# A change to a kernel

A Trainium2 kernel in Tile for eight cores. Each change is traced through the code before it is run; then its result is given, and at the end why.

## The inputs

From the reference program:

~~~python
kernel_name = 'mk_prb_d1_jaxref_r8_29ecdc'
_drawn_inputs = setup_float32
def setup_float32(seed: int=0):
    np.random.seed(seed)
    _w = jnp.asarray
    def _L0_attn_setup():
        import jax, jax.numpy as jnp
        import numpy as np
        B, T, C, H = (2, 256, 128, 16)
        D = C // H
        def _alibi_slopes(n_heads):
            return 2.0 ** (-(8.0 / n_heads) * jnp.arange(1, n_heads + 1, dtype=jnp.float32))
        key = jax.random.key(0)
        k1, k2, k3 = jax.random.split(key, 3)
        return {'x': jax.random.normal(k1, (B, T, C), dtype=jnp.float32), 'w_attn': jax.random.normal(k2, (C, 3 * C), dtype=jnp.float32) * 0.02, 'b_attn': jnp.zeros((3 * C,), dtype=jnp.float32), 'w_proj': jax.random.normal(k3, (C, C), dtype=jnp.float32) * 0.02, 'b_proj': jnp.zeros((C,), dtype=jnp.float32)}
    _L0_attn_in = _L0_attn_setup()
    def _L0_ffn_setup():
        import jax, jax.numpy as jnp
        import numpy as np
        E, H, I = (8, 128, 512)
        B, S = (4, 256)
        key = jax.random.key(0)
        k0, k1, k2, k3 = jax.random.split(key, 4)
        s = 0.02
        return {'hidden_states': jax.random.normal(k0, (B, S, H), dtype=jnp.float32), 'w1': jax.random.normal(k1, (E, H, I), dtype=jnp.float32) * s, 'b1': jnp.zeros((E, I), dtype=jnp.float32), 'w2': jax.random.normal(k2, (E, I, H), dtype=jnp.float32) * s, 'b2': jnp.zeros((E, H), dtype=jnp.float32), 'wr': jax.random.normal(k3, (H, E), dtype=jnp.float32) * s, 'br': jnp.zeros((E,), dtype=jnp.float32)}
    _L0_ffn_in = _L0_ffn_setup()
    _d = {'L0_attn_x': _L0_attn_in['x'], 'L0_attn_w_attn': _L0_attn_in['w_attn'], 'L0_attn_b_attn': _L0_attn_in['b_attn'], 'L0_attn_w_proj': _L0_attn_in['w_proj'], 'L0_attn_b_proj': _L0_attn_in['b_proj'], 'L0_ffn_w1': _L0_ffn_in['w1'], 'L0_ffn_b1': _L0_ffn_in['b1'], 'L0_ffn_w2': _L0_ffn_in['w2'], 'L0_ffn_b2': _L0_ffn_in['b2'], 'L0_ffn_wr': _L0_ffn_in['wr'], 'L0_ffn_br': _L0_ffn_in['br']}
    _x0 = _d['L0_attn_x']
    _d['L0_attn_x'] = jax.random.normal(jax.random.fold_in(jax.random.key(0), 1), (8, 512, 128), dtype=_x0.dtype)
    del _x0
    return _d
def setup_float32(seed=0):
    import zlib
    import numpy as np
    out = dict(_drawn_inputs(seed))
    spreads = {'L0_attn_b_attn': (0.0, 0.382),
     'L0_attn_b_proj': (0.0, 0.1),
     'L0_ffn_b1': (0.0, 0.631),
     'L0_ffn_b2': (0.0, 0.1),
     'L0_ffn_br': (0.0, 0.1)}
    factors = {'L0_attn_w_attn': 3.866}
    for name, (base, spread) in spreads.items():
        noise = np.random.default_rng([zlib.crc32(name.encode()), seed]).standard_normal(out[name].shape)
        drawn = base * np.exp(spread * noise) if base else spread * noise
        out[name] = jnp.asarray(drawn.astype(out[name].dtype))
    for name, factor in factors.items():
        out[name] = (out[name] * factor).astype(out[name].dtype)
    return out
def setup_inputs():
    return {k: jnp.asarray(v).astype(jnp.bfloat16) for k, v in setup_float32(0).items()}
~~~

## The kernel

This version passes the check below.

~~~python
import ml_dtypes
import numpy as np
import concourse.bass as bass
from concourse import mybir
from concourse.replica_groups import (
    PhysicalAddress,
    get_dma_mask_from_physical,
    logical_to_physical_core_id,
)
BF = mybir.dt.bfloat16
F16 = mybir.dt.float16
F32 = mybir.dt.float32
I32 = mybir.dt.int32
U32 = mybir.dt.uint32
AF = mybir.ActivationFunctionType
OP = mybir.AluOpType
AX = mybir.AxisListType
ET = mybir.EngineType
T, C, H, D = 512, 128, 16, 8
E, I = 8, 512
W = 64
ND = 7
NW = E + ND
S = NW * W
SC = float(1.0 / np.sqrt(8.0))
NF = 34
BIG = 1024.0
def input_shard_spec():
    return {"L0_attn_x": (("core_a", "core_b", "hbm"), None, None)}
def _bf(a):
    return np.asarray(a, dtype=np.float32).astype(ml_dtypes.bfloat16)
def _consts():
    p = np.arange(128)
    cb = np.zeros((128, 400), np.float32)
    cb[:, 0:128] = np.eye(128)
    cb[:, 128:256] = p[:, None] < p[None, :]
    cb[:, 256:384] = 1.0
    for h in range(H):
        lim = 71.0 - 32.0 * 2.0 ** (-(8.0 / H) * (h + 1))
        cb[8 * h : 8 * h + 8, 384 + h] = SC / lim
    cf = np.zeros((128, 144), np.float32)
    cf[:, 80:144] = (np.arange(8)[None, :] <= np.arange(8)[:, None]).reshape(1, 64)
    cf[:, 0:8] = p[:, None] + 128 * np.arange(8)[None, :]
    cf[:, 8:16] = np.arange(8)[None, :]
    cf[:, 16:24] = 64 * np.arange(8)[None, :]
    cf[:, 24:80] = np.tile(64.0 * (1 + np.arange(7)), 8)[None, :]
    pos = np.arange(T)
    r = np.arange(1, 16)
    feat = np.zeros((NF, T + 2), np.float32)
    feat[0, 0:T] = 1.0
    feat[1, 0:T] = pos - pos % 2
    feat[2, 0:T] = pos % 2
    feat[3:18, 0:T] = pos[None, :] // 32 == r[:, None]
    feat[18:33, 0:T] = -BIG * (pos[None, :] // 32 < r[:, None])
    feat[33, 0:T] = 1.0
    feat[0, T] = 1.0
    feat[33, T + 1] = 1.0
    aug = np.zeros((NF - 1, 2, 4, 4, 32), np.float32)
    for h in range(H):
        g, j = divmod(h, 4)
        s = 2.0 ** (-(8.0 / H) * (h + 1)) * np.sqrt(8.0)
        s1 = float(_bf(s))
        s2 = float(_bf(s - s1))
        s3 = float(_bf(s - s1 - s2))
        for i, v in enumerate((s1, s2, s3)):
            aug[0, 0, g, j, 8 + i] = v
            aug[0, 0, g, j, 11 + i] = v
            aug[1, 1, g, j, 8 + i] = 1.0
            aug[2, 1, g, j, 11 + i] = 1.0
        aug[1, 0, g, j, 14] = -1.0
        aug[0, 1, g, j, 14] = s1
        for i in range(15):
            aug[3 + i, 1, g, j, 15 + i] = 1.0
            aug[18 + i, 0, g, j, 15 + i] = 1.0
    es = np.zeros((8, 512), np.float32)
    for e in range(8):
        es[e, 64 * e : 64 * e + 64] = 1.0
    ft = np.einsum("rap,rt->pat", aug[1:, :, 0].reshape(NF - 2, 2, 128), feat[1 : NF - 1, 0:T])
    return _bf(cb), cf, _bf(feat), _bf(aug.reshape(NF - 1, 1024)), _bf(es), _bf(ft)
def kernel(tc, ins, outs):
    nc = tc.nc
    x = ins["L0_attn_x"]
    out = outs[0]
    cb_n, cf_n, feat_n, aug_n, es_n, ft_n = _consts()
    cb_d = nc.inline_tensor(cb_n, name="c_bf")
    cf_d = nc.inline_tensor(cf_n, name="c_f32")
    feat_d = nc.inline_tensor(feat_n, name="c_feat")
    aug_d = nc.inline_tensor(aug_n, name="c_aug")
    es_d = nc.inline_tensor(es_n, name="c_es")
    ft_d = nc.inline_tensor(ft_n.reshape(128, 1024), name="c_ft")
    mult, add, sub = OP.mult, OP.add, OP.subtract
    tri_of = lambda c: c[:, 80:144].rearrange("p (e i) -> p e i", i=8)
    with (
        tc.sbuf_pool(name="sb", bufs=1) as sb,
        tc.sbuf_pool(name="pp", bufs=8) as pp,
        tc.psum_pool(name="ps", bufs=1) as ps,
        tc.manual_schedule(engines={ET.PE, ET.Activation, ET.DVE}),
    ):
        def t(shape, dt, name):
            return sb.tile(shape, dt, name=name)
        def misc(shape, dt, name):
            return ps.tile(shape, dt, name=name, tag="misc", bufs=2)
        nc.scalar.preload_act_table_set("natural_log_exp_and_others")
        xs = t([128, 4, 128], BF, "xs")
        nc.sync.dma_start(out=xs[:], in_=x[0].rearrange("(p k) c -> p k c", k=4))
        cb = t([128, 400], BF, "cb")
        nc.scalar.dma_start(out=cb[:], in_=cb_d[:, :])
        wa = t([128, 384], BF, "wa")
        nc.sync.dma_start(out=wa[:], in_=ins["L0_attn_w_attn"][:, :])
        wr = t([128, 8], BF, "wr")
        nc.sync.dma_start(out=wr[:], in_=ins["L0_ffn_wr"][:, :])
        ident, ustr, ones = cb[:, 0:128], cb[:, 128:256], cb[:, 256:384]
        lim = cb[:, 384:400]
        wu = t([128, 512], BF, "wu")
        nc.vector.memset(wu[:].bitcast(U32), 0)
        eps = t([128, 1], F32, "eps")
        nc.vector.memset(eps[:], 1e-5)
        augl = t([128, 2, 4, 4, 32], BF, "augl")
        nc.vector.memset(augl[:].rearrange("r a g j d -> r (a g j d)").bitcast(U32), 0)
        feat = t([128, T + 2], BF, "feat")
        nc.vector.memset(feat[:].bitcast(U32), 0)
        nc.scalar.dma_start(out=feat[0:NF], in_=feat_d[:, :])
        nc.scalar.dma_start(
            out=augl[0 : NF - 1].rearrange("r a g j d -> r (a g j d)"), in_=aug_d[:, :]
        )
        ba = ins["L0_attn_b_attn"]
        nc.sync.dma_start(
            out=augl[NF - 1 : NF, :, :, :, 0:8].rearrange("r a g j d -> r (a g j) d"),
            in_=ba[0:256].rearrange("(r n d) -> r n d", r=1, d=8),
        )
        wqk = t([128, 2, 4, 4, 32], BF, "wqk")
        nc.gpsimd.memset(wqk[:].rearrange("p a g j d -> p (a g j d)").bitcast(U32), 0)
        nc.gpsimd.tensor_copy(
            out=wqk[:, :, :, :, 0:8].rearrange("p a g j d -> p (a g j) d"),
            in_=wa[:, 0:256].rearrange("p (n d) -> p n d", d=8),
        )
        bcol = t([128, 3], BF, "bcol")
        nc.sync.dma_start(out=bcol[:], in_=ba[:].rearrange("(a p) -> p a", p=128))
        v = t([128, 4, 16, 32], BF, "v")
        nc.gpsimd.memset(v[:].rearrange("p k h d -> p (k h d)").bitcast(U32), 0)
        nc.gpsimd.memset(v[:].rearrange("p k h d -> p (k h) d")[:, :, 8:9], 1.0)
        cf = t([128, 144], F32, "cf")
        nc.sync.dma_start(out=cf[:], in_=cf_d[:, :])
        iop, io8, e64 = cf[:, 0:8], cf[:, 8:16], cf[:, 16:24]
        thr = cf[:, 24:80].rearrange("p (e i) -> p e i", i=7)
        ft = t([128, 2, T], BF, "ft")
        nc.sync.dma_start(out=ft[:].rearrange("p a t -> p (a t)"), in_=ft_d[:, :])
        brb = t([128, 8], BF, "brb")
        nc.gpsimd.dma_start(out=brb[:], in_=ins["L0_ffn_br"][:].partition_broadcast(128))
        wp = t([128, 128], BF, "wp")
        nc.sync.dma_start(out=wp[:], in_=ins["L0_attn_w_proj"][:, :])
        w1s = t([128, 8, 512], BF, "w1s")
        w2s = t([128, 8, 4, 128], BF, "w2s")
        nc.sync.dma_start(out=w1s[:], in_=ins["L0_ffn_w1"].rearrange("e h i -> h e i"))
        nc.sync.dma_start(
            out=w2s[:], in_=ins["L0_ffn_w2"].rearrange("e (p k) c -> p e k c", k=4)
        )
        e8 = t([128, S], BF, "e8")
        nc.gpsimd.memset(e8[:, 0:512].bitcast(U32), 0)
        nc.gpsimd.dma_start(out=e8[0:8, 0:512], in_=es_d[:, :])
        b1s = t([128, 512], BF, "b1s")
        nc.gpsimd.memset(b1s[:].bitcast(U32), 0)
        nc.gpsimd.dma_start(out=b1s[0:8, :], in_=ins["L0_ffn_b1"][:, :])
        b2s = t([128, 128], BF, "b2s")
        nc.gpsimd.memset(b2s[:].bitcast(U32), 0)
        nc.gpsimd.dma_start(out=b2s[0:8, :], in_=ins["L0_ffn_b2"][:, :])
        bpb = t([128, 128], BF, "bpb")
        nc.gpsimd.dma_start(out=bpb[:], in_=ins["L0_attn_b_proj"][:].partition_broadcast(128))
        iot = t([128, S], F16, "iot")
        nc.gpsimd.iota(
            iot[:], pattern=[[1, S]], base=0, channel_multiplier=0,
            allow_small_or_imprecise_dtypes=True,
        )
        ones16 = t([128, 128], F16, "ones16")
        nc.gpsimd.memset(ones16[:], 1.0)
        id16 = t([128, 128], F16, "id16")
        nc.gpsimd.tensor_copy(out=id16[:], in_=ident)
        xb = t([128, 4, 128], F32, "xb")
        st = t([128, 4, 6], F32, "st")
        mv = t([128, 4, 2], F32, "mv")
        for k in range(4):
            nc.vector.bn_stats(out=st[:, k, :], in_=xs[:, k, :])
            nc.vector.bn_aggr(out=mv[:, k, :], in_=st[:, k, :])
        lnv = t([128, 4], F32, "lnv")
        rstd = t([128, 4], F32, "rstd")
        def warm(n, tag="misc"):
            wu_ps = ps.tile([128, 512], F32, name="wu_ps", tag=tag, bufs=2)
            for i in range(n):
                nc.tensor.matmul(
                    wu_ps[:], lhsT=wu[:, 0:128], rhs=wu[:], start=True, stop=True
                )
        def aug_mm(dst, a, g):
            nc.tensor.matmul(
                dst, lhsT=augl[:, a, g].rearrange("r j d -> r (j d)"), rhs=feat[:, 0:T],
                start=True, stop=False,
            )
        def w_mm(dst, a, g, rhs, start):
            nc.tensor.matmul(
                dst, lhsT=wqk[:, a, g].rearrange("p j d -> p (j d)"), rhs=rhs,
                start=start, stop=True,
            )
        bc8 = [128, 4, 8]
        m8 = t([128, 4, 8], F32, "m8")
        msk = t([128, 4, 8], BF, "msk")
        gate = t([128, 4], F32, "gate")
        ge = t([128, 4], F32, "ge")
        lg = t(bc8, F32, "lg")
        ix = t(bc8, U32, "ix")
        def route_logits():
            l1 = t(bc8, F32, "l1")
            nc.vector.tensor_tensor(
                out=l1[:], in0=mv[:, :, 0:1].to_broadcast(bc8),
                in1=rt_ps[:, 4:5, :].to_broadcast(bc8), op=mult,
            )
            nc.vector.tensor_tensor(out=l1[:], in0=rt_ps[:, 0:4, :], in1=l1[:], op=sub)
            nc.vector.tensor_tensor(
                out=l1[:], in0=l1[:], in1=rstd[:].unsqueeze(2).to_broadcast(bc8), op=mult
            )
            nc.vector.tensor_tensor(
                out=lg[:], in0=l1[:], in1=brb[:].unsqueeze(1).to_broadcast(bc8), op=add
            )
        def route_max():
            for k in range(4):
                nc.vector.max(out=m8[:, k, :], in_=lg[:, k, :])
            for k in range(4):
                nc.vector.max_index(out=ix[:, k, :], in_max=m8[:, k, :], in_values=lg[:, k, :])
        def route_mask():
            ef = t([128, 4], F32, "ef")
            nc.vector.tensor_copy(out=ef[:], in_=ix[:, :, 0])
            gt = t([128, 4], F32, "gt")
            nc.vector.tensor_tensor(out=gt[:], in0=m8[:, :, 1], in1=m8[:, :, 0], op=sub)
            nc.vector.tensor_tensor(
                out=msk[:], in0=io8.unsqueeze(1).to_broadcast(bc8),
                in1=ef[:].unsqueeze(2).to_broadcast(bc8), op=OP.is_equal,
            )
            nc.scalar.activation(out=ge[:], in_=gt[:], func=AF.Exp)
        def gates():
            nc.vector.tensor_scalar(out=ge[:], in0=ge[:], scalar1=1.0, scalar2=None, op0=add)
            nc.vector.reciprocal(out=gate[:], in_=ge[:])
        babs = t([128, 2], F32, "babs")
        limb = t([128, 16], F32, "limb")
        def bias_bound():
            nc.vector.tensor_reduce(
                out=babs[:], in_=bcol[:, 0:2].unsqueeze(2), axis=AX.X, op=OP.max,
                apply_absolute_value=True,
            )
            nc.vector.tensor_scalar(
                out=limb[:], in0=lim, scalar1=babs[:, 1:2], scalar2=None, op0=mult
            )
        warm(5, "y")
        xT_ps = misc([128, 512], BF, "xT_ps")
        for k in range(4):
            nc.tensor.transpose(xT_ps[:, k * 128 : k * 128 + 128], xs[:, k, :], ident)
        nc.scalar.activation(out=lnv[:], in_=mv[:, :, 1], func=AF.Ln, bias=eps[:])
        nc.scalar.activation(out=rstd[:], in_=lnv[:], func=AF.Exp, scale=-0.5)
        xT = t([128, 512], BF, "xT")
        nc.scalar.activation(out=xT[:], in_=xT_ps[:], func=AF.Copy)
        warm(3, "y")
        rt_ps = misc([128, 5, 8], F32, "rt_ps")
        for k in range(4):
            nc.tensor.matmul(
                rt_ps[:, k, :], lhsT=xT[:, k * 128 : k * 128 + 128], rhs=wr[:],
                start=True, stop=True,
            )
        nc.tensor.matmul(rt_ps[:, 4, :], lhsT=ones, rhs=wr[:], start=True, stop=True)
        pq0 = [ps.tile([128, 512], F32, name=f"pq0{a}", tag="sc", bufs=2) for a in range(2)]
        for a in (1, 0):
            aug_mm(pq0[a][:], a, 0)
        xn = t([128, 4, 128], BF, "xn")
        xnT = t([128, 512], BF, "xnT")
        xn_v = xnT[:].rearrange("p (a k) -> p a k", k=4)
        for h in range(2):
            xnT_ps = ps.tile([128, 2, 128], BF, name="xnT_ps", tag="y" if h else "misc", bufs=2)
            for k in (2 * h, 2 * h + 1):
                nc.vector.tensor_scalar(
                    out=xn[:, k, :], in0=xs[:, k, :], scalar1=mv[:, k, 0:1],
                    scalar2=rstd[:, k : k + 1], op0=sub, op1=mult,
                )
                nc.tensor.transpose(xnT_ps[:, k % 2, :], xn[:, k, :], ident)
            dst, src = xn_v[:, :, 2 * h : 2 * h + 2], xnT_ps[:].rearrange("p k a -> p a k")
            if h == 0:
                nc.scalar.activation(out=dst, in_=src, func=AF.Copy)
            else:
                route_logits()
                bias_bound()
                nc.vector.tensor_copy(out=dst, in_=src)
        route_max()
        ck = [ps.tile([128, 512], F32, name=f"ck{a}", tag="y", bufs=2) for a in range(2)]
        mx = [t([128, 1], F32, f"mx{a}") for a in range(2)]
        qk = t([128, 4, 2, 512], BF, "qk")
        for a in (1, 0):
            nc.tensor.matmul(
                ck[a][:], lhsT=wa[:, a * 128 : a * 128 + 128], rhs=xnT[:], start=True, stop=True
            )
            w_mm(pq0[a][:], a, 0, xnT[:], False)
            nc.scalar.activation(out=qk[:, 0, a], in_=pq0[a][:], func=AF.Copy)
            nc.vector.tensor_reduce(
                out=mx[a][:], in_=ck[a][:], axis=AX.X, op=OP.max, apply_absolute_value=True
            )
        bnr = t([128, 16], BF, "bnr")
        nc.vector.scalar_tensor_tensor(
            out=bnr[:], in0=lim, scalar=mx[1][:], in1=limb[:], op0=mult, op1=add
        )
        bnl = t([128, 1], BF, "bnl")
        nc.vector.tensor_tensor(out=bnl[:], in0=mx[0][:], in1=babs[:, 0:1], op=add)
        col_ps = misc([128, 2, 4, 2], F32, "col_ps")
        for i in range(2):
            for g in range(4):
                for a in range(2):
                    nc.tensor.matmul(
                        col_ps[:, i, g, a : a + 1],
                        lhsT=augl[:, a, g].rearrange("r j d -> r (j d)"),
                        rhs=feat[:, T + i : T + i + 1], start=True, stop=True,
                    )
        cols = t([128, 2, 4, 2], F32, "cols")
        nc.scalar.activation(out=cols[:], in_=col_ps[:], func=AF.Copy)
        route_mask()
        esc = t([128, 1], F32, "esc")
        safe = t([128, 1], F32, "safe")
        xnS = t([128, 512], BF, "xnS")
        col = t([128, 4, 2], F32, "col")
        def bound():
            bnd_ps = misc([128, 16], F32, "bnd_ps")
            nc.tensor.matmul(
                bnd_ps[:], lhsT=bnl[:].to_broadcast([128, 128]), rhs=bnr[:], start=True, stop=True
            )
            junk = t([128, 16], F32, "junk")
            nc.vector.tensor_scalar(
                out=junk[:], in0=bnd_ps[:], scalar1=1.0, scalar2=SC, op0=OP.is_le, op1=mult,
                accum_out=esc[:],
            )
            nc.vector.tensor_scalar(
                out=junk[:], in0=bnd_ps[:], scalar1=1.0, scalar2=1.0, op0=OP.is_le, op1=mult,
                accum_out=safe[:],
            )
            nc.vector.tensor_scalar(
                out=xnS[:], in0=xnT[:], scalar1=safe[:], scalar2=None, op0=mult
            )
            nc.vector.scalar_tensor_tensor(
                out=col[:], in0=cols[:, 1], scalar=safe[:], in1=cols[:, 0], op0=mult, op1=add
            )
        def values():
            vp = misc([128, 4, 128], F32, "vp")
            for k in range(4):
                nc.tensor.matmul(
                    vp[:, k, :], lhsT=xnT[:, k * 128 : k * 128 + 128], rhs=wa[:, 256:384],
                    start=True, stop=True,
                )
            nc.vector.tensor_copy(
                out=v[:, :, :, 0:8], in_=vp[:].rearrange("p k (h d) -> p k h d", d=8)
            )
        def project(g):
            for a in range(2):
                pq = misc([128, 512], F32, "pq")
                w_mm(pq[:], a, g, xnT[:] if a else xnS[:], True)
                nc.vector.scalar_tensor_tensor(
                    out=qk[:, g, a], in0=pq[:], scalar=col[:, g, a : a + 1], in1=ft[:, a],
                    op0=add, op1=add,
                )
        def proj_bias():
            bv_ps = misc([128, 128], F32, "bv_ps")
            nc.tensor.matmul(
                bv_ps[:], lhsT=bcol[:, 2:3].to_broadcast([128, 128]), rhs=wp[:],
                start=True, stop=True,
            )
            bvb = t([128, 128], F32, "bvb")
            nc.vector.tensor_tensor(out=bvb[:], in0=bv_ps[:], in1=bpb[:], op=add)
            nc.gpsimd.tensor_tensor(
                out=xb[:], in0=xs[:], in1=bvb[:].unsqueeze(1).to_broadcast([128, 4, 128]), op=add
            )
        dl = t([128, 8], F32, "dl")
        ewr = t([128, 7], F32, "ewr")
        slot = t([128, 4], F32, "slot")
        w1d = t([128, ND, 512], BF, "w1d")
        w2d = t([128, ND, 512], BF, "w2d")
        rkt = t([128, 5, 8], F32, "rkt")
        def ranks():
            rk = misc([128, 5, 8], F32, "rk")
            nc.tensor.matmul(
                rk[:, 0:4, :], lhsT=ustr, rhs=msk[:], start=True, stop=False, skip_group_check=True
            )
            for k in range(4):
                nc.tensor.matmul(
                    rk[:, k + 1 : 5, :], lhsT=ones,
                    rhs=msk[:, k : k + 1, :].to_broadcast([128, 4 - k, 8]),
                    start=False, stop=(k == 3), skip_group_check=True,
                )
            nc.vector.tensor_copy(out=rkt[:], in_=rk[:])
        def windows():
            cmp = t([128, 8, 7], F32, "cmp")
            nc.vector.tensor_tensor(
                out=cmp[:], in0=rkt[:, 4, :].unsqueeze(2).to_broadcast([128, 8, 7]), in1=thr,
                op=OP.is_gt,
            )
            wend = t([128, 8], F32, "wend")
            ext = t([128, 8], F32, "ext")
            nc.vector.tensor_reduce(out=ext[:], in_=cmp[:], axis=AX.X, op=add)
            cum = t([128, 8, 8], F32, "cum")
            nc.vector.tensor_tensor(
                out=cum[:], in0=ext[:].unsqueeze(1).to_broadcast([128, 8, 8]), in1=tri_of(cf),
                op=mult,
            )
            nc.vector.tensor_reduce(out=wend[:], in_=cum[:], axis=AX.X, op=add)
            ew = t([128, 7, 8], F32, "ew")
            nc.vector.tensor_tensor(
                out=ew[:], in0=wend[:].unsqueeze(1).to_broadcast([128, 7, 8]),
                in1=io8[:, 0:7].unsqueeze(2).to_broadcast([128, 7, 8]), op=OP.is_le,
            )
            nc.vector.tensor_reduce(out=ewr[:], in_=ew[:], axis=AX.X, op=add)
            nc.vector.tensor_scalar(
                out=ewr[:], in0=ewr[:], scalar1=7.0, scalar2=None, op0=OP.min
            )
            ewi = t([128, 7], I32, "ewi")
            nc.vector.tensor_copy(out=ewi[:], in_=ewr[:])
            _, regs = nc.values_load_multi_w_load_instructions(
                ewi[0:1, :], engines=[ET.SP], min_val=0, max_val=7,
                skip_runtime_bounds_check_because="clamped to 0..7 above",
            )
            for w in range(ND):
                nc.sync.dma_start(
                    out=w1d[:, w, :],
                    in_=ins["L0_ffn_w1"][bass.ds(regs[w], 1), :, :].rearrange("e h i -> h (e i)"),
                )
                nc.sync.dma_start(
                    out=w2d[:, w, :],
                    in_=ins["L0_ffn_w2"][bass.ds(regs[w], 1), :, :].rearrange(
                        "e (p k) c -> p (e k c)", k=4
                    ),
                )
            nc.vector.tensor_tensor(out=dl[:], in0=wend[:], in1=ext[:], op=sub)
            nc.vector.tensor_scalar(
                out=dl[:], in0=dl[:], scalar1=64.0, scalar2=448.0, op0=mult, op1=add
            )
            nc.vector.tensor_tensor(out=dl[:], in0=dl[:], in1=e64, op=sub)
            sel = t(bc8, F32, "sel")
            nc.vector.tensor_scalar(
                out=sel[:], in0=rkt[:, 0:4, :], scalar1=64.0, scalar2=None, op0=OP.is_ge
            )
            nc.vector.tensor_tensor(
                out=sel[:], in0=sel[:], in1=dl[:].unsqueeze(1).to_broadcast(bc8), op=mult
            )
            nc.vector.tensor_tensor(
                out=sel[:], in0=sel[:], in1=e64.unsqueeze(1).to_broadcast(bc8), op=add
            )
            nc.vector.tensor_tensor(out=sel[:], in0=rkt[:, 0:4, :], in1=sel[:], op=add)
            nc.vector.tensor_tensor(out=sel[:], in0=sel[:], in1=msk[:], op=mult)
            nc.vector.tensor_reduce(out=slot[:], in_=sel[:], axis=AX.X, op=add)
        def dyn_onehot():
            nc.vector.tensor_scalar(
                out=e8[:, 512:S].rearrange("e (w s) -> e w s", s=64),
                in0=ewr[:].unsqueeze(2).to_broadcast([128, 7, 64]),
                scalar1=iop[:, 0:1], scalar2=None, op0=OP.is_equal,
            )
        pm = t([128, 4, S], BF, "pm")
        dg = t([128, 4, 128], F16, "dg")
        slb = t([128, 512], F16, "slb")
        ptm = t([128, 8, 512], BF, "ptm")
        xg = t([128, S], BF, "xg")
        mT = t([128, 512], BF, "mT")
        def gather_matrix(i):
            lo, hi = ((0, 512), (512, S))[i]
            for k in range(4):
                nc.vector.tensor_scalar(
                    out=pm[:, k, lo:hi], in0=iot[:, lo:hi], scalar1=slot[:, k : k + 1],
                    scalar2=None, op0=OP.is_equal,
                )
        def gather(i):
            lo, hi = ((0, 512), (512, S))[i]
            xg_ps = misc([128, 512], F32, "xg_ps")
            for k in range(4):
                nc.tensor.matmul(
                    xg_ps[:, 0 : hi - lo], lhsT=xn[:, k, :], rhs=pm[:, k, lo:hi],
                    start=(k == 0), stop=(k == 3),
                )
            nc.vector.tensor_copy(out=xg[:, lo:hi], in_=xg_ps[:, 0 : hi - lo])
        def slot_diag():
            for k in range(4):
                nc.vector.tensor_scalar(
                    out=dg[:, k, :], in0=id16[:], scalar1=slot[:, k : k + 1], scalar2=None, op0=mult
                )
        def slots_bc():
            sl_ps = misc([128, 512], F32, "sl_ps")
            nc.tensor.matmul(
                sl_ps[:], lhsT=ones16[:], rhs=dg[:].rearrange("p k c -> p (k c)"),
                start=True, stop=True,
            )
            nc.vector.tensor_copy(out=slb[:], in_=sl_ps[:])
        def scatter_matrix(js):
            for j in js:
                nc.vector.tensor_scalar(
                    out=ptm[:, j, :], in0=slb[:], scalar1=iop[:, j : j + 1], scalar2=None,
                    op0=OP.is_equal,
                )
        def mask_T():
            m_ps = misc([128, 512], BF, "m_ps")
            for k in range(4):
                nc.tensor.transpose(m_ps[0:8, k * 128 : k * 128 + 128], msk[:, k, :], ident)
            nc.vector.memset(mT[:].bitcast(U32), 0)
            nc.vector.tensor_copy(out=mT[0:8, :], in_=m_ps[0:8, :])
        hs = t([128, NW, 4, 64], BF, "hs")
        y2 = t([128, 8, 128], BF, "y2")
        def w1c(w, k):
            src = w1s[:, w, :] if w < E else w1d[:, w - E, :]
            return src[:, k::4]
        def w2c(w, k):
            return w2s[:, w, k, :] if w < E else w2d[:, w - E, k * 128 : k * 128 + 128]
        def up(h_ps, w0, nw):
            per = 512 // (nw * 64)
            for k in range(4):
                nc.tensor.matmul(
                    h_ps[:, k, 0:nw, :], lhsT=b1s[:, k::4],
                    rhs=e8[:, w0 * 64 : (w0 + nw) * 64].rearrange("e (w s) -> e w s", s=64),
                    start=(k % per == 0), stop=False, skip_group_check=True,
                )
            for w in range(w0, w0 + nw):
                for k in range(4):
                    nc.tensor.matmul(
                        h_ps[:, k, w - w0, :], lhsT=w1c(w, k), rhs=xg[:, w * 64 : w * 64 + 64],
                        start=False, stop=True, skip_group_check=True,
                    )
        def act(h_ps, w0, nw):
            nc.scalar.activation(
                out=hs[:, w0 : w0 + nw].rearrange("p w k s -> p k w s"),
                in_=h_ps[:, :, 0:nw, :], func=AF.Gelu,
            )
        def down(w0, nw, tag):
            y2p = ps.tile([128, 2, 128], F32, name="y2p", tag=tag, bufs=2)
            for w in range(w0, w0 + nw, 2):
                for k in range(4):
                    for o, ww in ((0, w), (64, w + 1)):
                        if ww < w0 + nw:
                            nc.tensor.matmul(
                                y2p[o : o + 64, (w - w0) // 2, :], lhsT=hs[:, ww, k, :],
                                rhs=w2c(ww, k), start=(k == 0), stop=(k == 3),
                                skip_group_check=True,
                            )
            j0 = w0 // 2
            if nw % 2 == 0:
                nc.vector.tensor_copy(
                    out=y2[:, j0 : j0 + nw // 2, :], in_=y2p[:, 0 : nw // 2, :]
                )
            else:
                if nw > 1:
                    nc.vector.tensor_copy(
                        out=y2[:, j0 : j0 + nw // 2, :], in_=y2p[:, 0 : nw // 2, :]
                    )
                nc.vector.tensor_copy(
                    out=y2[0:64, j0 + nw // 2, :], in_=y2p[0:64, nw // 2, :]
                )
        yt = t([128, 4, 512], BF, "yt")
        yn = t([128, 4, 4, 4, 8], BF, "yn")
        kbs_of = ((0,), (1,), (2, 3))
        def scores(u):
            g, r = divmod(u, 6)
            kbs, jp = kbs_of[r // 2], r % 2
            n = sum((4 - kb) * 128 for kb in kbs)
            s_ps = ps.tile([128, 2, 512], F32, name="s_ps", tag="sc", bufs=2)
            col = 0
            for kb in kbs:
                nn = (4 - kb) * 128
                for i in range(2):
                    o = 32 * (2 * jp + i)
                    nc.tensor.matmul(
                        s_ps[:, i, col : col + nn],
                        lhsT=qk[o : o + 30, g, 1, kb * 128 : kb * 128 + 128],
                        rhs=qk[o : o + 30, g, 0, kb * 128 : 512],
                        start=True, stop=True,
                    )
                col += nn
            if u == 0:
                bound()
            p = pp.tile([128, 2, 512], BF, name="p")
            nc.scalar.activation(
                out=p[:, :, 0:n], in_=s_ps[:, :, 0:n], func=AF.Exp,
                scale=esc[:] if g == 0 else SC,
            )
            if len(kbs) == 1:
                nc.gpsimd.affine_select(
                    out=p[:, :, 0:128], in_=p[:, :, 0:128], pattern=[[0, 2], [1, 128]],
                    compare_op=OP.is_ge, fill=0.0, base=0, channel_multiplier=-1,
                )
            else:
                for c in (0, 256):
                    nc.gpsimd.affine_select(
                        out=p[:, :, c : c + 128], in_=p[:, :, c : c + 128],
                        pattern=[[0, 2], [1, 128]],
                        compare_op=OP.is_ge, fill=0.0, base=0, channel_multiplier=-1,
                    )
            return p
        def pv(n, pts, yp):
            g, r = divmod(n, 3)
            col = 0
            for kb in kbs_of[r]:
                nn = (4 - kb) * 128
                for j in range(4):
                    nc.tensor.matmul(
                        yp[32 * j : 32 * j + 32, kb * 128 : 512],
                        lhsT=v[:, kb, 4 * g + j, :],
                        rhs=pts[j // 2][:, j % 2, col : col + nn],
                        start=(kb == 0), stop=(kb == 3), skip_group_check=True,
                    )
                col += nn
        def unload(g, yp):
            nc.vector.tensor_copy(out=yt[:, g, :], in_=yp[:])
        def normalize(g):
            yq = ps.tile([128, 4, 4, 32], BF, name="yq", tag="y" if g == 3 else "misc", bufs=2)
            for k in range(4):
                nc.tensor.transpose(
                    yq[:, k].rearrange("p j d -> p (j d)"), yt[:, g, k * 128 : k * 128 + 128], ident
                )
            rec = t([128, 4, 4, 1], F32, f"rec{g}")
            nc.vector.reciprocal(out=rec[:], in_=yq[:, :, :, 8:9])
            nc.vector.tensor_tensor(
                out=yn[:, :, g], in0=yq[:, :, :, 0:8],
                in1=rec[:].to_broadcast([128, 4, 4, 8]), op=mult,
            )
        hA = []
        def early_up(i):
            h = misc([128, 4, 2, 64], F32, "hA")
            up(h, 2 * i, 2)
            hA.append(h)
        fill = {
            (0, 1): [values, ranks, lambda: warm(3)],
            (1, 0): [lambda: project(1)],
            (1, 1): [lambda: warm(2), windows, gates],
            (2, 1): [lambda: pv_of((0, 1)), proj_bias, lambda: warm(1)],
            (3, 1): [lambda: project(2), lambda: gather_matrix(0), slot_diag],
            (4, 1): [lambda: pv_of((2, 3))],
            (5, 1): [slots_bc, lambda: gather(0), lambda: gather_matrix(1)],
            (6, 1): [lambda: pv_of((4, 5))],
            (7, 1): [lambda: project(3), lambda: normalize(0), lambda: scatter_matrix(range(0, 2))],
            (8, 1): [lambda: pv_of((6, 7)), lambda: scatter_matrix(range(2, 4))],
            (9, 1): [lambda: gather(1), lambda: normalize(1), mask_T, dyn_onehot],
            (10, 1): [lambda: pv_of((8, 9)), lambda: scatter_matrix(range(4, 8))],
            (11, 0): [lambda: early_up(0)],
            (11, 1): [lambda: normalize(2), lambda: early_up(1)],
        }
        pts, acc = {}, None
        def pv_of(ns):
            nonlocal acc
            for n in ns:
                g, r = divmod(n, 3)
                if r == 0:
                    acc = ps.tile([128, 512], F32, name="yp", tag="y", bufs=2)
                pv(n, pts.pop(n), acc)
                if r == 2:
                    unload(g, acc)
        for n in range(12):
            pair = []
            for i in range(2):
                pair.append(scores(2 * n + i))
                pts[n] = pair
                for f in fill.get((n, i), ()):
                    f()
        act(hA[0], 0, 2)
        act(hA[1], 2, 2)
        def up_act(w0, nw):
            h = ps.tile([128, 4, 4, 64], F32, name="h_ps", tag="sc", bufs=2)
            up(h, w0, nw)
            act(h, w0, nw)
        def up_act2(w0, nw, tag):
            h = ps.tile([128, 4, 2, 64], F32, name="hA", tag=tag, bufs=2)
            up(h, w0, nw)
            act(h, w0, nw)
        up_act(4, 4)
        pv_of((10, 11))
        up_act(8, 4)
        down(0, 4, "misc")
        normalize(3)
        up_act2(12, 2, "y")
        down(4, 4, "misc")
        up_act2(14, 1, "y")
        yT_ps = misc([128, 512], BF, "yT_ps")
        for k in range(4):
            nc.tensor.transpose(
                yT_ps[:, k * 128 : k * 128 + 128], yn[:, k].rearrange("p g j d -> p (g j d)"), ident
            )
        yT = t([128, 512], BF, "yT")
        nc.vector.tensor_copy(out=yT[:], in_=yT_ps[:])
        mo = ps.tile([128, 4, 128], F32, name="mo", tag="sc", bufs=2)
        for k in range(4):
            nc.tensor.matmul(
                mo[:, k, :], lhsT=mT[:, k * 128 : k * 128 + 128], rhs=b2s[:],
                start=(k == 0), stop=False, skip_group_check=True,
            )
        def scatter(js):
            for k in range(4):
                for j in js:
                    np_ = 128 if j < 7 else 64
                    nc.tensor.matmul(
                        mo[:, k, :], lhsT=ptm[0:np_, j, k * 128 : k * 128 + 128],
                        rhs=y2[0:np_, j, :], start=False, stop=(j == 7), skip_group_check=True,
                    )
        scatter((0, 1))
        down(8, 4, "misc")
        pr = ps.tile([128, 4, 128], F32, name="pr", tag="y", bufs=2)
        for k in range(4):
            nc.tensor.matmul(pr[:, k, :], lhsT=yT[:, k::4], rhs=wp[:], start=True, stop=True)
        xa = t([128, 4, 128], F32, "xa")
        nc.vector.tensor_tensor(out=xa[:], in0=pr[:], in1=xb[:], op=add)
        scatter((2, 3))
        down(12, 3, "misc")
        scatter((4, 5))
        scatter((6, 7))
        mine = t([128, 4, 128], BF, "mine")
        for k in range(4):
            nc.vector.scalar_tensor_tensor(
                out=mine[:, k, :], in0=mo[:, k, :], scalar=gate[:, k : k + 1], in1=xa[:, k, :],
                op0=mult, op1=add,
            )
        every = t([128, 8, 512], BF, "every")
        nc.gpsimd.memset(every[:].rearrange("p r f -> p (r f)").bitcast(U32), 0)
        with tc.collective(replica_groups=[list(range(8))], shared_outs=[every[:]], sems=2) as cc:
            for arm in tc.SwitchCoreId([ET.Pool]):
                base = arm.logical - arm.logical % 8
                phys = [logical_to_physical_core_id(base + r, arm.node_id_4) for r in range(8)]
                root = PhysicalAddress.from_phys(phys[0])
                rank = arm.logical % 8
                for i in range(2):
                    cc.remote_dma(
                        every[:, rank, i * 256 : i * 256 + 256],
                        mine[:, 2 * i : 2 * i + 2].rearrange("p k c -> p (k c)"),
                        remote_sem=cc.sems[i], pid=root.pnc, routing_id=root.rid,
                        dma_engine_mask=get_dma_mask_from_physical(phys[rank], phys[0]),
                    )
                if rank == 0:
                    total = sum(
                        get_dma_mask_from_physical(q, phys[0]).bit_count() for q in phys
                    )
                    for i in range(2):
                        cc.wait_inc(cc.sems[i], total, acquire=[every[:, :, i * 256 : i * 256 + 256]])
        ov = out[:, :, :].rearrange("b (p k) c -> p b (k c)", k=4)
        for i in range(2):
            nc.sync.dma_start(
                out=ov[:, :, i * 256 : i * 256 + 256], in_=every[:, :, i * 256 : i * 256 + 256]
            )
~~~

## The check

Each version is built for the chip and then run in the instruction-level simulator with its race detector on. The run must end, and the outputs must be finite and agree with the reference within bounds. A version can fail by a data race, a semaphore race, a deadlock, NaN or inf, wrong values, a read of memory that it has not written, or a refusal by the build. The simulator fills memory that was never written with NaN and refuses most reads of bytes that still belong to an earlier tile. Tile gives a tile its slot at its first write; tiles of one tag take their slots in the order in which the code first writes them, while other ready work may be reordered; a deadlock over slots is found when the kernel is built. The race detector takes semaphore waits and drains, with what follows from them, as order. Queue order serves between TensorE's matmuls and transposes, except in the row-tile case below; on another engine it does not order a compute instruction's write after an earlier compute instruction's read, whatever the distance. It also counts as data races, when nothing orders them, two engines on one PSUM bank and 32-partition quadrant, reads included; two matmuls from different row tiles of one tiling mode into one bank and quadrant; and two Pool instructions in which different Q7 cores both read or both write the same 16 partitions, the cores being counted from each operand's start partition. A wait on an engine's compute instruction covers its earlier compute instructions. Most reads of SBUF or PSUM bytes last written under another tensor's name are refused, padding included.

## Change 1, to the kernel above

~~~diff
--- before.py
+++ after.py
@@ -176,10 +176,17 @@
         id16 = t([128, 128], F16, "id16")
         nc.gpsimd.tensor_copy(out=id16[:], in_=ident)
         xb = t([128, 4, 128], F32, "xb")
+        band = t([128, 896], F32, "band")
+        nc.gpsimd.memset(band[:], 0.0)
+        nc.gpsimd.affine_select(
+            out=band[:], in_=band[:], pattern=[[-1, 896]], compare_op=OP.is_ge, fill=-1e30,
+            base=384, channel_multiplier=1,
+        )
         st = t([128, 4, 6], F32, "st")
         mv = t([128, 4, 2], F32, "mv")
         for k in range(4):
             nc.vector.bn_stats(out=st[:, k, :], in_=xs[:, k, :])
+        for k in range(4):
             nc.vector.bn_aggr(out=mv[:, k, :], in_=st[:, k, :])
         lnv = t([128, 4], F32, "lnv")
         rstd = t([128, 4], F32, "rstd")
@@ -547,6 +554,68 @@
                 nc.vector.tensor_copy(
                     out=y2[0:64, j0 + nw // 2, :], in_=y2p[0:64, nw // 2, :]
                 )
+        def load_flag():
+            flag = t([1, 1], I32, "flag")
+            nc.vector.tensor_copy(out=flag[:], in_=safe[0:1, :])
+            _, regs = nc.values_load_multi_w_load_instructions(
+                flag[:], engines=[ET.PE, ET.Activation, ET.DVE], min_val=0, max_val=1,
+                skip_runtime_bounds_check_because="the flag is 0 or 1",
+            )
+            return regs[0]
+        def exact_attention():
+            for g in range(4):
+                qe = t([128, 2, 512], BF, "qe")
+                for a in range(2):
+                    pe = misc([128, 512], F32, "pe")
+                    aug_mm(pe[:], a, g)
+                    w_mm(pe[:], a, g, xnT[:], False)
+                    nc.vector.tensor_copy(out=qe[:, a], in_=pe[:])
+                for qt in range(4):
+                    n = qt * 128 + 128
+                    ye = ps.tile([128, 128], F32, name="ye", tag="y", bufs=2)
+                    for jp in range(2):
+                        se = ps.tile([128, 2, 512], F32, name="se", tag="sc", bufs=2)
+                        for i in range(2):
+                            o = 32 * (2 * jp + i)
+                            nc.tensor.matmul(
+                                se[:, i, 0:n], lhsT=qe[o : o + 15, 0, qt * 128 : n],
+                                rhs=qe[o : o + 15, 1, 0:n], start=True, stop=True,
+                            )
+                        sf = t([128, 2, 512], F32, "sf")
+                        nc.vector.scalar_tensor_tensor(
+                            out=sf[:, :, 0:n], in0=se[:, :, 0:n], scalar=SC,
+                            in1=band[:, 384 - qt * 128 : 512].unsqueeze(1).to_broadcast([128, 2, n]),
+                            op0=mult, op1=add,
+                        )
+                        top = t([128, 2], F32, "top")
+                        nc.vector.tensor_reduce(
+                            out=top[:], in_=sf[:, :, 0:n], axis=AX.X, op=OP.max
+                        )
+                        nc.vector.tensor_tensor(
+                            out=sf[:, :, 0:n], in0=sf[:, :, 0:n],
+                            in1=top[:].unsqueeze(2).to_broadcast([128, 2, n]), op=sub,
+                        )
+                        pr_e = t([128, 2, 512], BF, "pr_e")
+                        nc.scalar.activation(out=pr_e[:, :, 0:n], in_=sf[:, :, 0:n], func=AF.Exp)
+                        tr = ps.tile([128, 2, 4, 128], BF, name="tr", tag="misc", bufs=2)
+                        for i in range(2):
+                            for kb in range(qt + 1):
+                                nc.tensor.transpose(
+                                    tr[:, i, kb], pr_e[:, i, kb * 128 : kb * 128 + 128], ident
+                                )
+                        te = t([128, 2, 4, 128], BF, "te")
+                        nc.vector.tensor_copy(out=te[:, :, 0 : qt + 1], in_=tr[:, :, 0 : qt + 1])
+                        for i in range(2):
+                            j = 2 * jp + i
+                            for kb in range(qt + 1):
+                                nc.tensor.matmul(
+                                    ye[32 * j : 32 * j + 32, :], lhsT=v[:, kb, 4 * g + j, :],
+                                    rhs=te[:, i, kb], start=(kb == 0), stop=(kb == qt),
+                                    skip_group_check=True,
+                                )
+                    nc.vector.tensor_copy(out=yt[:, g, qt * 128 : n], in_=ye[:])
+                if g < 3:
+                    normalize(g)
         yt = t([128, 4, 512], BF, "yt")
         yn = t([128, 4, 4, 4, 8], BF, "yn")
         kbs_of = ((0,), (1,), (2, 3))
@@ -608,13 +677,14 @@
                 nc.tensor.transpose(
                     yq[:, k].rearrange("p j d -> p (j d)"), yt[:, g, k * 128 : k * 128 + 128], ident
                 )
-            rec = t([128, 4, 4, 1], F32, f"rec{g}")
+            rec = t([128, 4, 4, 1], F32, "rec")
             nc.vector.reciprocal(out=rec[:], in_=yq[:, :, :, 8:9])
             nc.vector.tensor_tensor(
                 out=yn[:, :, g], in0=yq[:, :, :, 0:8],
                 in1=rec[:].to_broadcast([128, 4, 4, 8]), op=mult,
             )
         hA = []
+        flags = []
         def early_up(i):
             h = misc([128, 4, 2, 64], F32, "hA")
             up(h, 2 * i, 2)
@@ -623,7 +693,7 @@
             (0, 1): [values, ranks, lambda: warm(3)],
             (1, 0): [lambda: project(1)],
             (1, 1): [lambda: warm(2), windows, gates],
-            (2, 1): [lambda: pv_of((0, 1)), proj_bias, lambda: warm(1)],
+            (2, 1): [lambda: pv_of((0, 1)), lambda: flags.append(load_flag()), proj_bias, lambda: warm(1)],
             (3, 1): [lambda: project(2), lambda: gather_matrix(0), slot_diag],
             (4, 1): [lambda: pv_of((2, 3))],
             (5, 1): [slots_bc, lambda: gather(0), lambda: gather_matrix(1)],
@@ -652,8 +722,6 @@
                 pts[n] = pair
                 for f in fill.get((n, i), ()):
                     f()
-        act(hA[0], 0, 2)
-        act(hA[1], 2, 2)
         def up_act(w0, nw):
             h = ps.tile([128, 4, 4, 64], F32, name="h_ps", tag="sc", bufs=2)
             up(h, w0, nw)
@@ -662,8 +730,12 @@
             h = ps.tile([128, 4, 2, 64], F32, name="hA", tag=tag, bufs=2)
             up(h, w0, nw)
             act(h, w0, nw)
+        pv_of((10, 11))
+        with tc.If(flags[0] == 0):
+            exact_attention()
+        act(hA[0], 0, 2)
+        act(hA[1], 2, 2)
         up_act(4, 4)
-        pv_of((10, 11))
         up_act(8, 4)
         down(0, 4, "misc")
         normalize(3)
~~~

### Trace

1. The hunks, in order.
   - `band` [128,896] F32 is added in SBUF, written by Pool `memset` and then `affine_select`. The `bn_aggr` calls move into a second loop over k.
   - `load_flag` is added: `flag` [1,1] I32 and registers on PE, Activation and DVE. `exact_attention` is added, with SBUF `qe`, `sf`, `top`, `pr_e`, `te` and PSUM `pe` and `tr` (tag "misc"), `se` (tag "sc"), `ye` (tag "y"). It also calls `normalize(g)` for g<3.
   - `rec{g}` becomes one name, `rec`. A `flags` list is added.
   - The fill at (2,1) gains `load_flag`.
   - The two calls `act(hA[0], 0, 2)` and `act(hA[1], 2, 2)` move from right after the score loop to after the new `tc.If`. `pv_of((10, 11))` moves to before the `If`, and so before `up_act(4, 4)`.

2. `band` values. The select keeps 0 where 384 + p - c >= 0 and otherwise fills -1e30. For query tile qt the slice starts at 384 - 128·qt, so column k has c = 384 - 128·qt + k, and the condition becomes 128·qt + p >= k. That is the causal mask. The slice length is 512 - (384 - 128·qt) = 128 + 128·qt = n: 128 at qt=0, 384 at qt=2, 512 at qt=3. `memset(band[:], 0.0)` covers all 896 columns first. Both instructions start at partition 0, so each Q7 core reads its own 16 partitions.

3. The `bn_stats` split. Each `mv[:, k, :]` still follows its `st[:, k, :]`, with three more DVE instructions between the two than before at k=0. Tile emits the waits on `st`, so the reordering changes no value.

4. SBUF space. The new tiles are `band` 3584, `qe` 2048, `sf` 4096, `pr_e` 2048 and `te` 2048 bytes plus small ones, about 14 KiB per partition. The large old tiles (`w1s`, `w2s`, `w1d`, `w2d`, `pm`, `ptm`, `hs`, `qk`, `every` at 7 to 8 KiB each, `pp` at 16 KiB, and the rest) come to roughly 135 KiB. The Trainium skill's SBUF page gives about 208 KiB usable, so the margin is far above 5 KiB.

5. The flag. `safe` is written in `bound()`, called at u=0. `flag` copies `safe[0:1, :]` at (2,1), later in code order on the same DVE, with a Tile dependency. `safe` is a product of comparisons, 0 or 1, and converts to I32 exactly. Every engine used inside the `If` (PE, Activation, DVE) receives the register; no Pool or DMA instruction stands inside it.

6. Does the shared `rec` break `normalize`? Each call allocates `rec` with one slot, writes it with `reciprocal` and reads it in the next `tensor_tensor`. Both are DVE instructions in code order, so the previous `rec` has been read before the next is written. No cycle arises from it.

7. PSUM operands in `exact_attention`. `pe` is [128,512] F32, one bank. `se` spans two banks; for jp=0 the row tiles at o=0 and o=32 write `se[:, 0]` and `se[:, 1]`, separate banks, so different row tiles do not meet in one bank. `ye[32 * j : 32 * j + 32, :]` gives each j its own quadrant, which separates the `first_mm` zero regions. `tr` is 2·4·128 BF = 2048 bytes, one bank. `scalar_tensor_tensor` takes one PSUM tensor input, `se`, and `band` from SBUF, which is within the one-PSUM-input limit on the Trainium skill's PSUM page.

8. Can "y" block at the moved `pv_of((10, 11))`? The accumulator for g=3 is allocated at n=9, in the (10,1) fill. Calls n=10 and n=11 reuse `acc`, and n=11 has r=2, so `unload(3, acc)` reads it before the `If`. That slot then becomes free for `ye`. The p tiles it needs come from the finished loop. Closed by `if r == 2: unload(g, acc)`.

9. Can "sc" block? `s_ps` for u=22 and u=23 is read by its Exp activation inside `scores`, issued before the `If`. Both slots come free for `se`, and each `se` is read by the `sf` instruction in the same trip. Nothing outside the block is needed.

10. Can "misc" block? It has `bufs=2`. Its last allocations before the `If`:
   - (11,0): `early_up(0)` writes `hA[0]`, taking one slot, call it A.
   - (11,1): `normalize(2)` writes `yq` in slot B; `reciprocal` and `tensor_tensor` read it, and B is released.
   - (11,1): `early_up(1)` writes `hA[1]`, taking B.
   
   The only readers of these two tiles are `act(hA[0], 0, 2)` and `act(hA[1], 2, 2)`. In the old code they followed the loop directly, so A and B came free before `down(0, 4, "misc")`. Now they are placed after the `If`.

11. First trip of the block: g=0, a=0. `pe = misc([128, 512], F32, "pe")` gets its slot at its first write, `aug_mm(pe[:], a, g)`. Both slots belong to `hA[0]` and `hA[1]`. The PE write waits for a release, and the release depends on a Gelu activation that code order puts after the `If`.

12. Could the scheduler hoist that activation ahead of the block? `tc.manual_schedule(engines={ET.PE, ET.Activation, ET.DVE})` puts the Activation queue under code order. The `If` is a unit that outside instructions cannot enter, and Activation takes part in it through the flag register and the `pr_e` Exp. The Gelu therefore stands after the `If` on Activation, while the block cannot finish without `pe`. `pe` feeds `qe`, which feeds `se`, `sf` and then `pr_e`, so the wait closes on itself: block, slot, Gelu, block.

13. Does a run that never takes the branch escape? Slots are assigned when the kernel is built, whatever the value of `flag`. The cycle is met in building the block, even though the drawn inputs may make `safe` equal 1.

14. Remaining places. After the `If`, `up_act(4, 4)` uses "sc" and `down(0, 4, "misc")` follows both activations, so the tail would be sound on its own. The `tr` tile and the inner `normalize` also ask for "misc" and would meet the same full pool.

15. Weighing. The mask, shapes, operands and space hold. The slot cycle between `hA[0]`/`hA[1]` and `pe` is certain on any schedule that keeps code order, and it is met at build, before anything runs. The forecast is a deadlock over the two "misc" slots.

Verdict before the run: it deadlocks (chance of passing: 4 in 100).

### Result

The version deadlocked.

~~~text
concourse.bass_interp.DeadlockException: Deadlock detected!
Tile pe_757 (needed by I-755, BassTileConditionalBlock from kernel.py::734) is waiting for a slot of tag 'misc' of pool 'ps' (bufs=2); all of that tag's slots are held by hA_699, hA_729.
If the tiles on a line above must be live at the same time, raise bufs= for their tag or give some of them another tag.
Core 0, ins I-1584, InstActivation from kernel.py::529 deadlocked waiting for instruction I-755, BassTileConditionalBlock from kernel.py::734 to start in instruction I-1584
Core 0, ins I-1585, InstActivation from kernel.py::529 deadlocked waiting for instruction I-1584, InstActivation from kernel.py::529 to start in instruction I-1585
Core 0, ins I-1587, InstMatmult from kernel.py::517 deadlocked waiting for instruction I-755, BassTileConditionalBlock from kernel.py::734 to start in instruction I-1587
Core 0, ins I-1587, InstMatmult from kernel.py::517 deadlocked waiting for instruction I-1555, InstMatmult from kernel.py::580 to start in instruction I-1587
Core 0, ins I-1588, InstMatmult from kernel.py::517 deadlocked waiting for instruction I-1587, InstMatmult from kernel.py::517 to start in instruction I-1588
Core 0, ins I-1588, InstMatmult from kernel.py::517 deadlocked waiting for instruction I-1555, InstMatmult from kernel.py::580 to start in instruction I-1588
Core 0, ins I-1589, InstMatmult from kernel.py::517 deadlocked waiting for instruction I-1588, InstMatmult from kernel.py::517 to start in instruction I-1589
Core 0, ins I-1590, InstMatmult from kernel.py::517 deadlocked waiting for instruction I-1588, 
~~~

## Trying a fix

Steps 10 to 12 found it: `pe_757`, needed by block I-755, finds both "misc" slots held by `hA_699` and `hA_729`, while Activation I-1584 waits for I-755. The repair puts both slots' readers, the two Gelu calls, ahead of the `If`.

~~~diff
--- before.py
+++ after.py
@@ -731,9 +731,9 @@
             up(h, w0, nw)
             act(h, w0, nw)
+        act(hA[0], 0, 2)
+        act(hA[1], 2, 2)
         pv_of((10, 11))
         with tc.If(flags[0] == 0):
             exact_attention()
-        act(hA[0], 0, 2)
-        act(hA[1], 2, 2)
         up_act(4, 4)
         up_act(8, 4)
~~~

Both `hA` tiles are now read before the block, so `pe`, `tr` and the inner `yq` can rotate through the two "misc" slots. The "y" and "sc" tiles written earlier also have their readers ahead of the `If`. The patch adds no tile and changes no operand. What remains is a fault hidden behind the deadlock, in the flag registers or in single-slot tiles reused inside the block; this weighs little against the closed cycle. Chance of passing: 88 in 100.

The patched version passed the check.

The run confirms that the two Gelu calls ahead of the block end the deadlock, and that the rest of the change passes the build and the check; the patched version was not run on a chip. The value of `flag` is not printed, so the run does not show whether the body of `exact_attention` was executed. The patch cures the fault. It gives up the change's placing of these calls after the `If`. Another place to mend is the tag of `pe`, `tr` and the inner `yq`: "y" has no unread holder at the block's entry.

## Why change 1 failed

The deciding rules are that a tile keeps its slot until its accessors are done, that an `If` is scheduled as one unit, and that Activation is in `manual_schedule`, so its code order stands. In the passing kernel the two `act` calls followed the score loop directly, before the next "misc" request, `down(0, 4, "misc")`.

On a chip. The build stops while the instructions are being ordered, so no program exists and nothing reaches a chip.

The trace in hindsight. The forecast of a deadlock was right. Steps 10 to 12 decided it, and they hold. Step 13's question, whether an untaken branch escapes, is settled: the slots are ordered at build.

Step 6 concludes rightly, but its reason is too weak: DVE queue order alone does not order the write of the next `rec` after the read of the previous one; Tile's wait for the single slot does. Step 4's total, "roughly 135 KiB", is an estimate, not a sum. Step 14 rightly adds `tr` and the inner `normalize`; in the patched version both stay on "misc", which has no unread holder when the block is entered.

To carry over. When a Tile `If` block is inserted between the writes of tiles and the calls that read them last, count for each tag the slots still held at the block's entry and check that the block can get its own.
